# A change to a kernel

A Trainium2 kernel in raw Bass. Each change is traced through the code before it is run; then its result is given, and at the end why.

## The inputs

From the reference program:

~~~python
kernel_name = 'mk_flamingo_gated_d1_seqx_r4_583c89'
~~~

The reference program's inputs, by name, type and shape:

~~~text
x: float32 [16, 128, 1024]
ctx_4096: float32 [16, 128, 1024]
g_xattn: float32 [1]
g_ffn: float32 [1]
L0_xattn_Wq: float32 [512, 128]
L0_xattn_Wk: float32 [512, 128]
L0_xattn_Wv: float32 [512, 128]
L0_xattn_Wo: float32 [128, 512]
L0_xattn_bo: float32 [128]
L0_xattn_g: float32 [1, 128, 1]
L0_ffn_A: float32 [64, 16, 1024]
L0_ffn_B: float32 [64, 1024, 16]
L0_ffn_Wr: float32 [64, 1024]
~~~

## The kernel

This version passes the check below. Parts that the changes do not touch are left out, as marked.

~~~python
import concourse.bass as bass
from concourse import mybir
from contextlib import ExitStack
import math
def flamingo_layer(nc, x, ctx, g_xattn, g_ffn, Wq, Wk, Wv, Wo, bo, g, A, B, Wr, x2_dram, out):
    f32 = mybir.dt.float32
    f32r = mybir.dt.float32r
    i32 = mybir.dt.int32
    ALU = mybir.AluOpType
    ACT = mybir.ActivationFunctionType
    AX = mybir.AxisListType
    NB, C, N = x.shape
    HD = Wq.shape[0]
    DH = 64
    P = 128
    H = HD // DH
    CH = HD // P
    BK = N // P
    HF = N // 512
    E, R = A.shape[0], A.shape[1]
    KR = E * R
    LN_EPS = 1e-5
    MIN_SS = 1e-24
    MAGIC = 1597463007
    NEWTON = 3
    NCH = 2 + 3 * NEWTON
    NEG = -3.0e38
    def started(b):
        return not (isinstance(b, int) and b == 0)
    def wait_apart(eng, turns, *waits):
        for sem, value in waits:
            eng.wait_ge(sem, value)
        eng.sem_inc(turns, 1)
# ... lines 34 to 47 left out
    def three_pass(psum, whi, wlo, mhi, mlo, start, stop):
        nc.tensor.matmul(psum, whi, mhi, start=start, stop=False)
        nc.tensor.matmul(psum, wlo, mhi, start=False, stop=False)
        return nc.tensor.matmul(psum, whi, mlo, start=False, stop=stop)
    outer = ExitStack()
    with outer:
        def const(name, shape, dt=f32):
            return outer.enter_context(nc.sbuf_tensor(name, shape, dt))
        def osem(name):
            return outer.enter_context(nc.semaphore(name))
# ... lines 58 to 62 left out
        EARLY = 2
# ... lines 64 to 68 left out
        ps = outer.enter_context(nc.psum_tensor("ps", [P, 8, 512], f32))
        psK = ps[:, 0:2, :]
        psQ = ps[:, 2:4, :]
        psT = ps[:, 4:6, :]
        psX = ps[:, 6:8, :]
        with ExitStack() as ph:
            def sb(name, shape, dt=f32):
                return ph.enter_context(nc.sbuf_tensor(name, shape, dt))
            def sem(name):
                return ph.enter_context(nc.semaphore(name))
# ... lines 79 to 107 left out
            osb = sb("osb", [P, N])
            osq = sb("osq", [P, N])
            usb = sb("usb", [P, N])
# ... lines 111 to 139 left out
                sem("u_done"), sem("x2_done"))
            def run(eng, body):
                body(0, head=True, tail=False, late=False, ahead=True)
                body(1, head=True, tail=True, late=False, ahead=True)
                with eng.Fori(2, NB - 1) as b:
                    body(b, head=True, tail=True, late=True, ahead=True)
                body(NB - 1, head=True, tail=True, late=True, ahead=False)
                body(NB, head=False, tail=True, late=True, ahead=False)
                body(NB + 1, head=False, tail=False, late=True, ahead=False)
# ... lines 149 to 151 left out
                def load(dst, src, b, s):
                    sp.dma_start(dst, src[bass.ds(b, 1)].rearrange("o p n -> (o p) n")).then_inc(s, 16)
# ... lines 154 to 160 left out
                def body(b, head, tail, late, ahead):
                    if late:
                        wait_apart(sp, sp_turns, (x2_done, b - 1))
                        sp.dma_start(x2_dram[bass.ds(b - 2, 1)].rearrange("o p n -> (o p) n"),
                                     x2[:, :]).then_inc(x2_stored, 16)
                        if tail:
                            load(x_res[:, :], x, b - 1, xres_loaded)
                    if ahead:
                        wait_apart(sp, sp_turns, (c_T, 2 * b + 2))
                        wait_apart(sp, sp_turns, (ctx_lo, 2 * b + 2))
                        load(ctx_in[:, :], ctx, b + 1, ctx_loaded)
                        if not (isinstance(b, int) and b == NB - 2):
                            wait_apart(sp, sp_turns, (xn_done, b + 2))
                            load(x_in[:, :], x, b + 2, x_loaded)
# ... lines 175 to 187 left out
            def _(pool):
# ... lines 189 to 197 left out
                def lo_ctx(b, h):
                    pool.wait_ge(ctx_hi, 2 * b + h + 1)
                    v = slice(512 * h, 512 * h + 512)
                    nc.gpsimd.tensor_tensor(cx[1][:, v], ctx_in[:, v], cx[0][:, v].bitcast(f32),
                                            ALU.subtract).then_inc(ctx_lo, 1)
                def lo_xn(b, h):
                    pool.wait_ge(xn_hi, 2 * b + h + 1)
                    v = slice(512 * h, 512 * h + 512)
                    nc.gpsimd.tensor_tensor(xs[1][:, v], xn[:, v], xs[0][:, v].bitcast(f32),
                                            ALU.subtract).then_inc(xn_lo, 1)
                def halve(b, p):
                    pool.wait_ge(q_exp, 4 * b + p + 1)
                    if p > 1 or started(b):
                        pool.wait_ge(q_sum, 4 * b + p - 1)
                    v = qe[:, p, :].rearrange("p (h d) -> p h d", d=DH)
                    nc.gpsimd.tensor_tensor(qhalf[:, p % 2, :].rearrange("p (h d) -> p h d", d=DH // 2),
                                            v[:, :, 0:DH // 2], v[:, :, DH // 2:DH], ALU.add).then_inc(q_half, 1)
                def normalise(b, p):
                    pool.wait_ge(q_rec, 4 * b + p + 1)
                    v = qe[:, p, :].rearrange("p (h d) -> p h d", d=DH)
                    w = qrec[:, p, :].unsqueeze(2).broadcast_to([P, 2 * H, DH])
                    nc.gpsimd.tensor_tensor(v, v, w, ALU.mult).then_inc(q_norm, 1)
                def gated(b, h):
                    pool.wait_ge(rn_out, 2 * b + h + 1)
                    v = slice(512 * h, 512 * h + 512)
                    nc.gpsimd.tensor_tensor(usb[:, v], osb[:, v], usb[:, v], ALU.mult).then_inc(u_done, 1)
                def finish(b):
                    pool.wait_ge(xres_loaded, 16 * (b + 1))
                    if started(b):
                        pool.wait_ge(x2_stored, 16 * b)
                    pool.wait_ge(u_done, 2 * b + 2)
                    nc.gpsimd.tensor_tensor(x2[:, :], usb[:, :], x_res[:, :], ALU.add).then_inc(x2_done, 1)
                def body(b, head, tail, late, ahead):
                    if tail:
                        halve(b - 1, 3)
                    if head:
                        lo_xn(b, 1)
                    if tail and not head:
                        normalise(b - 1, 2)
                        normalise(b - 1, 3)
                    if late and tail:
                        gated(b - 2, 0)
                        gated(b - 2, 1)
                    if tail and head:
                        normalise(b - 1, 2)
                        normalise(b - 1, 3)
                    if late and head:
                        finish(b - 2)
                    if head:
                        halve(b, 0)
                    if tail:
                        pool.wait_ge(m_hi, b)
                        nc.gpsimd.tensor_tensor(mts[1][:, :, :], mt[:, :, :], mts[0][:, :, :].bitcast(f32),
                                                ALU.subtract).then_inc(m_lo, 1)
                    if tail and not head:
                        finish(b - 2)
                    if head:
                        normalise(b, 0)
                    if ahead:
                        lo_ctx(b + 1, 0)
                        lo_ctx(b + 1, 1)
                    if head:
                        halve(b, 1)
                        normalise(b, 1)
                    if ahead:
                        lo_xn(b + 1, 0)
                    if head:
                        halve(b, 2)
# ... lines 266 to 270 left out
            def _(act):
# ... lines 272 to 280 left out
                def norm_x(b):
                    act.wait_ge(nbias_done, b + 1)
                    nc.scalar.activation(xn[:, :], x_in[:, :], ACT.Identity, bias=nbias[:, 0:1],
                                         scale=rstd).then_inc(xn_done, 1)
                def hi_ctx(b, h):
                    act.wait_ge(ctx_loaded, 16 * (b + 1))
                    if started(b):
                        act.wait_ge(k_mm, 4 * b)
                    v = slice(512 * h, 512 * h + 512)
                    nc.scalar.activation(cx[0][:, v], ctx_in[:, v], ACT.Copy).then_inc(ctx_hi, 1)
                def hi_xn(b, h):
                    if started(b):
                        act.wait_ge(q_mm, 4 * b - 4 + 2 * h + 2)
                    act.wait_ge(xn_done, b + 1)
                    v = slice(512 * h, 512 * h + 512)
                    nc.scalar.activation(xs[0][:, v], xn[:, v], ACT.Copy).then_inc(xn_hi, 1)
                hi_ctx(0, 0)
                hi_ctx(0, 1)
                act.wait_ge(wT_done, 1)
                nc.scalar.activation(wk[0][:, :], psT[:, 0, :], ACT.Copy).then_inc(w_hi, 1)
                act.wait_ge(wT_done, 2)
                nc.scalar.activation(wq[0][:, :], psT[:, 1, :], ACT.Copy).then_inc(w_hi, 1)
                norm_x(0)
                hi_xn(0, 0)
                def exp_k(b, j):
                    act.wait_ge(k_max, 4 * b + j + 1)
                    if j == 0 and started(b):
                        act.wait_ge(k_rec, b)
                    if j >= 2 or started(b):
                        act.wait_ge(k_T, 8 * b + 2 * j - 2)
                    nc.scalar.activation(ek[:, j % 2, :].rearrange("p (a n) -> p a n", a=HF), psK,
                                         ACT.Exp, bias=kmax[:, j:j + 1],
                                         accum_out=ksum[:, j:j + 1]).then_inc(k_exp, 1)
                def exp_q(b, p):
                    act.wait_ge(q_shift, 4 * b + p + 1)
                    if started(b):
                        act.wait_ge(q_T, 8 * b + 2 * p - 6)
                    nc.scalar.activation(qe[:, p, :].rearrange("p (a n) -> p a n", a=2), psQ,
                                         ACT.Exp).then_inc(q_exp, 1)
                def hi_q(b, p):
                    for h in range(2):
                        act.wait_ge(q_T, 8 * b + 2 * p + h + 1)
                        nb = 2 * p + h
                        nc.scalar.activation(qT[0][:, :, nb * P:nb * P + P],
                                             psT[:, h, :].rearrange("p (j n) -> p j n", n=P),
                                             ACT.Copy).then_inc(q_hi, 1)
                def hi_k(b, j):
                    for h in range(2):
                        act.wait_ge(k_T, 8 * b + 2 * j + h + 1)
                        nc.scalar.activation(ekT[0][:, 4 * h:4 * h + 4, j * P:j * P + P],
                                             psT[:, h, :].rearrange("p (n d) -> p n d", d=P),
                                             ACT.Copy).then_inc(k_hi, 1)
                def out_o(b, h):
                    if h == 0 and not started(b):
                        act.wait_ge(gcol_done, 2)
                    act.wait_ge(o_mm, 2 * b + h + 1)
                    v = slice(512 * h, 512 * h + 512)
                    nc.scalar.activation(osq[:, v], psX[:, h, :], ACT.Square, bias=bo_col).then_inc(o_sq, 1)
                    nc.scalar.activation(osb[:, v], psX[:, h, :], ACT.Identity, bias=gbo[:, 0:1],
                                         scale=gcol[:, 0:1]).then_inc(o_out, 1)
                def hi_c(b, h):
                    act.wait_ge(c_T, 2 * b + h + 1)
                    nc.scalar.activation(cT[0][:, 4 * h:4 * h + 4, :], psT[:, h, :].rearrange("p (n c) -> p n c", c=P),
                                         ACT.Copy).then_inc(c_hi, 1)
                def body(b, head, tail, late, ahead):
                    if tail:
                        exp_q(b - 1, 3)
                    if not started(b):
                        hi_c(b, 0)
                        hi_c(b, 1)
                    if head:
                        hi_xn(b, 1)
                    if late and tail:
                        for h in range(2):
                            act.wait_ge(rn_mm, 2 * b - 4 + h + 1)
                            nc.scalar.activation(usb[:, 512 * h:512 * h + 512], psT[:, h, :],
                                                 ACT.Copy).then_inc(rn_out, 1)
                    if tail:
                        act.wait_ge(kc_mm, b)
                        nc.scalar.activation(kc[0][:, :], psX[:, 0, :], ACT.Copy).then_inc(kc_hi, 1)
                    if head:
                        if started(b):
                            hi_c(b, 0)
                            hi_c(b, 1)
                        else:
                            act.wait_ge(g_loaded, 64)
                            nc.scalar.activation(gates[:, :], g_raw[:, 0:2], ACT.Tanh).then_inc(tanh_done, 1)
                            act.wait_ge(wT_done, 3)
                            nc.scalar.activation(woT[:, :, :].rearrange("p a b -> p (a b)"), psX[:, 0, :],
                                                 ACT.Copy).then_inc(w_hi, 1)
                        exp_q(b, 0)
                        exp_k(b, 1)
                    if tail:
                        hi_q(b - 1, 1)
                        act.wait_ge(m_scaled, 2 * b)
                        nc.scalar.activation(mts[0][:, :, :], mt[:, :, :], ACT.Copy).then_inc(m_hi, 1)
                    if ahead:
                        act.wait_ge(xn_lo, 2 * b + 2)
                        norm_x(b + 1)
                    if head:
                        hi_k(b, 0)
                        exp_k(b, 2)
                    if head:
                        exp_q(b, 1)
                    if tail:
                        hi_q(b - 1, 2)
                    if ahead:
                        hi_ctx(b + 1, 0)
                        hi_ctx(b + 1, 1)
                    if head:
                        if not started(b):
                            act.wait_ge(fold_done, 1)
                            for par in range(2):
                                nc.scalar.activation(wvo[0][:, :, par * P:par * P + P],
                                                     psX[:, par, :].rearrange("p (j o) -> p j o", o=P),
                                                     ACT.Copy, scale=DH ** -0.5).then_inc(fold_hi, 1)
                        hi_k(b, 1)
                        exp_k(b, 3)
                    if tail:
                        hi_q(b - 1, 3)
                        out_o(b - 1, 0)
                    if head:
                        exp_q(b, 2)
# ... lines 404 to 409 left out
                    if head:
                        hi_q(b, 0)
                    if tail:
                        out_o(b - 1, 1)
# ... lines 414 to 418 left out
            def _(dve):
                NS = HF + 2
                def stats(b):
                    dve.wait_ge(x_loaded, 16 * (b + 1))
                    for h in range(HF):
                        nc.vector.bn_stats(bn[:, h, :], x_in[:, 512 * h:512 * h + 512]).then_inc(stats_step, 1)
                    wait_apart(dve, dve_turns, (stats_step, NS * b + HF), *([(nbias_done, b)] if started(b) else []))
                    nc.vector.bn_aggr(mv[:, :], bn[:, :, :].rearrange("p a b -> p (a b)")).then_inc(stats_step, 1)
                    dve.wait_ge(stats_step, NS * b + HF + 1)
                    nc.vector.tensor_scalar(root_s[:, BK:BK + 1], mv[:, 1:2], LN_EPS, None, ALU.add).then_inc(stats_step, 1)
                def roots(run, norms, var):
                    cols = slice(0 if norms is not None else BK, BK + 1 if var is not None else BK)
                    if norms is not None:
                        dve.wait_ge(ss_mm, norms + 1)
                        nc.vector.tensor_scalar(root_s[:, 0:BK], psX[:, 1, 0:BK], MIN_SS, None,
                                                ALU.max).then_inc(ss_read, 1)
                        dve.wait_ge(ss_read, norms + 1)
                    if var is not None:
                        dve.wait_ge(stats_step, NS * (var + 1))
                    for k in range(NCH):
                        if k == 1 and var is not None and started(var):
                            dve.wait_ge(xn_done, var)
                        rsqrt_step(dve, k, root_y[:, cols], root_t[:, cols], root_s[:, cols], root_step, NCH * run)
                    if var is not None:
                        dve.wait_ge(root_step, NCH * (run + 1))
                        nc.vector.scalar_tensor_tensor(nbias[:, :], mv[:, 0:1], -1.0, rstd, ALU.mult,
                                                       ALU.mult).then_inc(nbias_done, 1)
                stats(0)
                for n, w in enumerate((wk, wq)):
                    if n == 1:
                        roots(0, None, 0)
                    dve.wait_ge(w_hi, n + 1)
                    nc.vector.tensor_tensor(w[1][:, :], psT[:, n, :], w[0][:, :].bitcast(f32),
                                            ALU.subtract).then_inc(w_lo, 1)
                def max_k(b, j):
                    dve.wait_ge(k_mm, 4 * b + j + 1)
                    nc.vector.tensor_reduce(kmax[:, j:j + 1], psK, axis=AX.XY, op=ALU.max,
                                            negate=True).then_inc(k_max, 1)
                def max_q(b, p):
                    dve.wait_ge(q_mm, 4 * b + p + 1)
                    nc.vector.tensor_reduce(qmax[:, p % 2, :], psQ.rearrange("p a (h d) -> p (a h) d", d=DH),
                                            axis=AX.X, op=ALU.max, negate=True).then_inc(q_max, 1)
                def sum_q(b, p):
                    dve.wait_ge(q_half, 4 * b + p + 1)
                    nc.vector.tensor_reduce(qsum[:, p, :], qhalf[:, p % 2, :].rearrange("p (h d) -> p h d", d=DH // 2),
                                            axis=AX.X, op=ALU.add).then_inc(q_sum, 1)
                    dve.wait_ge(q_sum, 4 * b + p + 1)
                    nc.vector.reciprocal(qrec[:, p, :], qsum[:, p, :]).then_inc(q_rec, 1)
                def lo_q(b, p, h):
                    dve.wait_ge(q_hi, 8 * b + 2 * p + h + 1)
                    v = slice((2 * p + h) * P, (2 * p + h + 1) * P)
                    nc.vector.tensor_tensor(qT[1][:, :, v], psT[:, h, :].rearrange("p (j n) -> p j n", n=P),
                                            qT[0][:, :, v].bitcast(f32), ALU.subtract).then_inc(q_lo, 1)
                def lo_k(b, j, h):
                    dve.wait_ge(k_hi, 8 * b + 2 * j + h + 1)
                    n, w = slice(4 * h, 4 * h + 4), slice(j * P, j * P + P)
                    nc.vector.tensor_tensor(ekT[1][:, n, w], psT[:, h, :].rearrange("p (n d) -> p n d", d=P),
                                            ekT[0][:, n, w].bitcast(f32), ALU.subtract).then_inc(k_lo, 1)
                def lo_c(b, h):
                    dve.wait_ge(c_hi, 2 * b + h + 1)
                    n = slice(4 * h, 4 * h + 4)
                    nc.vector.tensor_tensor(cT[1][:, n, :], psT[:, h, :].rearrange("p (n c) -> p n c", c=P),
                                            cT[0][:, n, :].bitcast(f32), ALU.subtract).then_inc(c_lo, 1)
                def finish_last(b):
                    dve.wait_ge(xres_loaded, 16 * (b + 1))
                    dve.wait_ge(x2_stored, 16 * b)
                    for h in range(2):
                        v = slice(512 * h, 512 * h + 512)
                        dve.wait_ge(rn_mm, 2 * b + h + 1)
                        nc.vector.tensor_tensor(usb[:, v], osb[:, v], psT[:, h, :], ALU.mult).then_inc(u_done, 1)
                        dve.wait_ge(u_done, 2 * b + h + 1)
                        last = nc.vector.tensor_tensor(x2[:, v], usb[:, v], x_res[:, v], ALU.add)
                    last.then_inc(x2_done, 1)
                def scale_m(b, par):
                    dve.wait_ge(m_mm, b + 1)
                    dve.wait_ge(k_rec, b + 1)
                    v = psX.rearrange("p a (c w) -> p (a c) w", w=2 * P)
                    r = slice(DH * par, DH * par + DH)
                    nc.vector.tensor_tensor(mt[r, :, :], v[r, :, par * P:par * P + P],
                                            krec[r, :].unsqueeze(2).broadcast_to([DH, CH, P]),
                                            ALU.mult).then_inc(m_scaled, 1)
                def body(b, head, tail, late, ahead):
                    if not started(b):
                        max_q(b, 0)
                        lo_c(b, 0)
                        lo_c(b, 1)
                    if ahead:
                        stats(b + 1)
                    if late or ahead:
                        roots(b + 1, b - 2 if late else None, b + 1 if ahead else None)
                    if late and not tail:
                        finish_last(b - 2)
                    if tail:
                        sum_q(b - 1, 2)
                        sum_q(b - 1, 3)
                    if head and started(b):
                        max_q(b, 0)
                    if tail:
                        dve.wait_ge(kc_hi, b)
                        nc.vector.tensor_tensor(kc[1][:, :], psX[:, 0, :], kc[0][:, :].bitcast(f32),
                                                ALU.subtract).then_inc(kc_lo, 1)
                    if head:
                        if started(b):
                            lo_c(b, 0)
                            lo_c(b, 1)
                        max_k(b, 1)
                    if tail and not head:
                        lo_q(b - 1, 1, 0)
                        lo_q(b - 1, 1, 1)
                    if tail:
                        scale_m(b - 1, 0)
                        scale_m(b - 1, 1)
                    if tail and head:
                        lo_q(b - 1, 1, 0)
                        lo_q(b - 1, 1, 1)
                    if head:
                        max_q(b, 1)
                        max_k(b, 2)
                        lo_k(b, 0, 0)
                        lo_k(b, 0, 1)
                        sum_q(b, 0)
                    if tail:
                        lo_q(b - 1, 2, 0)
                        lo_q(b - 1, 2, 1)
                    if head:
                        max_k(b, 3)
                        max_q(b, 2)
                        lo_k(b, 1, 0)
                        lo_k(b, 1, 1)
                        if not started(b):
                            dve.wait_ge(tanh_done, 1)
                            nc.vector.scalar_tensor_tensor(gcol[:, :], g_raw[:, 2:3], math.sqrt(C), gates[:, 0:1],
                                                           ALU.mult, ALU.mult).then_inc(gcol_done, 1)
                            dve.wait_ge(gcol_done, 1)
                            nc.vector.tensor_tensor(gbo[:, :], gcol[:, :], g_raw[:, 3:4],
                                                    ALU.mult).then_inc(gcol_done, 1)
                            dve.wait_ge(fold_hi, 2)
                            for par in range(2):
                                nc.vector.scalar_tensor_tensor(wvo[1][:, :, par * P:par * P + P],
                                                               psX[:, par, :].rearrange("p (j o) -> p j o", o=P),
                                                               DH ** -0.5,
                                                               wvo[0][:, :, par * P:par * P + P].bitcast(f32),
                                                               ALU.mult, ALU.subtract).then_inc(fold_lo, 1)
                    if tail:
                        lo_q(b - 1, 3, 0)
# ... lines 564 to 567 left out
                    if ahead:
                        max_k(b + 1, 0)
                    if head:
                        sum_q(b, 1)
# ... lines 572 to 581 left out
            def _(pe):
# ... lines 583 to 588 left out
                def transpose_wo():
                    pe.wait_ge(wvo_loaded, 32)
                    for j in range(CH):
                        last = nc.tensor.transpose(psX[:, 0, j * P:j * P + P], wstage[:, 3, j, :], ident[:, :])
                    last.then_inc(wT_done, 1)
                def fold_weights():
                    pe.wait_ge(w_hi, 3)
                    for par in range(2):
                        r = slice(DH * par, DH * par + DH)
                        for j in range(CH):
                            last = nc.tensor.matmul(psX[:, par, j * P:j * P + P], wstage[r, 2, j, :],
                                                    woT[r, j, :], start=True, stop=True)
                    last.then_inc(fold_done, 1)
                def free_T(task, h):
                    if task is None:
                        return
                    kind, b, n = task
                    if kind == "c":
                        pe.wait_ge(c_lo, 2 * b + h + 1)
                    if kind == "k":
                        pe.wait_ge(k_lo, 8 * b + 2 * n + h + 1)
                    if kind == "q":
                        pe.wait_ge(q_lo, 8 * b + 2 * n + h + 1)
                    if kind == "r":
                        pe.wait_ge(rn_out, 2 * b + h + 1)
                def mm_k(b, j):
# ... lines 615 to 625 left out
                    last.then_inc(k_mm, 1)
                def mm_q(b, p):
                    if p % 2 == 0:
                        pe.wait_ge(xn_lo, 2 * b + p // 2 + 1)
                    if p > 0:
                        pe.wait_ge(q_exp, 4 * b + p)
                    elif started(b):
                        pe.wait_ge(q_exp, 4 * b)
                    for h in range(2):
                        w = slice(P * (2 * p + h), P * (2 * p + h) + P)
                        last = three_pass(psQ[:, h, :], xs[0][:, w], xs[1][:, w], wq[0][:, :], wq[1][:, :],
                                          True, True)
                    last.then_inc(q_mm, 1)
                def shift_q(b, p):
                    pe.wait_ge(q_max, 4 * b + p + 1)
                    for h in range(2):
                        m = qmax[:, p % 2, h * H:h * H + H].unsqueeze(2).broadcast_to([P, H, DH])
                        last = nc.tensor.matmul(psQ[:, h, :], ident_r[:, :], m, start=False, stop=True,
                                                skip_group_check=True)
                    last.then_inc(q_shift, 1)
                def tr_c(b, before):
                    for h in range(2):
                        free_T(before, h)
                        for n in range(4):
                            w = (4 * h + n) * P
                            last = nc.tensor.transpose(psT[:, h, n * P:n * P + P], ctx_in[:, w:w + P], ident[:, :])
                        last.then_inc(c_T, 1)
                def tr_k(b, j, before):
                    pe.wait_ge(k_exp, 4 * b + j + 1)
                    for h in range(2):
                        free_T(before, h)
                        for n in range(4):
                            w = (4 * h + n) * P
                            last = nc.tensor.transpose(psT[:, h, n * P:n * P + P], ek[:, j % 2, w:w + P], ident[:, :])
                        last.then_inc(k_T, 1)
                def tr_q(b, p, before):
                    pe.wait_ge(q_norm, 4 * b + p + 1)
                    for h in range(2):
                        free_T(before, h)
                        for j in range(CH):
                            w = h * HD + j * P
                            last = nc.tensor.transpose(psT[:, h, j * P:j * P + P], qe[:, p, w:w + P], ident[:, :])
                        last.then_inc(q_T, 1)
# ... lines 669 to 681 left out
                def fold(b):
                    pe.wait_ge(kc_lo, b + 1)
                    if started(b):
                        pe.wait_ge(ss_read, b)
                    for j in range(CH):
                        w = slice(P * j, P * j + P)
                        last = three_pass(psX[:, j // 2, (j % 2) * 2 * P:(j % 2) * 2 * P + 2 * P],
                                          kc[0][:, w], kc[1][:, w], wvo[0][:, j, :], wvo[1][:, j, :], True, True)
                    last.then_inc(m_mm, 1)
                def output(b, h, chunks):
                    if h == 0:
                        pe.wait_ge(m_lo, b + 1)
                    if chunks[0] == 0:
                        pe.wait_ge(q_lo, 8 * b + 4 * h + 4)
                    v = slice(512 * h, 512 * h + 512)
                    for j in chunks:
                        last = three_pass(psX[:, h, :], mts[0][:, j, :], mts[1][:, j, :], qT[0][:, j, v],
                                          qT[1][:, j, v], j == 0, j == CH - 1)
                    if chunks[-1] == CH - 1:
                        last.then_inc(o_mm, 1)
                def square_norms(b):
                    pe.wait_ge(ones_ready, 1)
                    pe.wait_ge(o_sq, 2 * b + 2)
                    pe.wait_ge(o_out, 2 * b + 2)
                    for n in range(BK):
                        last = nc.tensor.matmul(psX[:, 1, n:n + 1], osq[:, n * P:n * P + P], ones[:, :],
                                                start=True, stop=True)
                    last.then_inc(ss_mm, 1)
                def spread_norms(b, before):
                    pe.wait_ge(root_step, NCH * (b + 4))
                    for h in range(2):
                        free_T(before, h)
                        for n in range(4):
                            dst = psT[:, h, n * P:n * P + P]
                            col = 4 * h + n
                            last = nc.tensor.matmul(dst, root_y[:, col:col + 1].broadcast_to([P, P]), ident[:, :],
                                                    start=True, stop=True)
                        last.then_inc(rn_mm, 1)
                def early_weights():
                    pe.wait_ge(k_exp, 4 * NB)
                    pe.wait_ge(q_exp, 4 * NB)
                    for t in range(EARLY):
                        pe.wait_ge(st_loaded[t], 16)
                        for h in range(2):
                            for n in range(4):
                                last = nc.tensor.transpose(ps[:, 2 * t + h, n * P:n * P + P],
                                                           stage[:, t, (4 * h + n) * P:(4 * h + n + 1) * P],
                                                           ident[:, :])
                            last.then_inc(w_T, 1)
                def body(b, head, tail, late, ahead):
# ... lines 732 to 739 left out
                    if head:
# ... lines 741 to 744 left out
                        mm_q(b, 0)
                    if late and not tail:
                        early_weights()
                    if late:
# ... lines 749 to 751 left out
                    if head:
# ... lines 753 to 755 left out
                        shift_q(b, 0)
                    if tail and head:
                        fold(b - 1)
                    if tail:
                        tr_q(b - 1, 1, next(turn))
                    if tail and not head:
                        fold(b - 1)
                    if head:
                        mm_q(b, 1)
                        mm_k(b, 2)
                        tr_k(b, 0, next(turn))
                    if tail and head:
                        output(b - 1, 0, range(CH // 2))
                    if head:
                        shift_q(b, 1)
                        if not started(b):
                            fold_weights()
                    if tail:
                        tr_q(b - 1, 2, next(turn))
                    if head:
                        mm_k(b, 3)
                        mm_q(b, 2)
                        tr_k(b, 1, next(turn))
                    if tail and head:
                        output(b - 1, 0, range(CH // 2, CH))
                    if head:
                        shift_q(b, 2)
                    if tail:
                        tr_q(b - 1, 3, next(turn))
                    if ahead:
                        mm_k(b + 1, 0)
                    if head:
                        tr_k(b, 2, next(turn))
                    if tail:
                        if not head:
                            output(b - 1, 0, range(CH))
                        output(b - 1, 1, range(CH))
                    if head:
                        tr_q(b, 0, next(turn))
                        mm_q(b, 3)
                        tr_k(b, 3, next(turn))
                    if tail:
                        square_norms(b - 1)
                    if head:
                        shift_q(b, 3)
                pe.wait_ge(w_lo, 1)
                mm_k(0, 0)
                run(pe, body)
        ffn_phase(nc, ident, gates, ps, stage, st_loaded, w_T, EARLY, x2_stored, x2_first, x2_loaded, started, wait_apart, rsqrt_step,
                  three_pass, A, B, Wr, x2_dram, out)
def load_weight_rows(sp, t, A, B, stage, st_loaded, b_ready, w_T):
    E, R, D = A.shape
    P = 128
    EC, KC, ND = P // R, E * R // P, D // P
    slots = len(st_loaded)
    if t >= slots:
        before = t - slots
        if before < KC:
            sp.wait_ge(w_T, 2 * before + 2)
        else:
            k = before - KC
            sp.wait_ge(b_ready[k % 2], k // 2 + 1)
    slot = stage[:, t % slots, :]
    if t < KC:
        sp.dma_start(slot, A.rearrange("(k e) r d -> k (e r) d", e=EC)[t]).then_inc(st_loaded[t % slots], 16)
    else:
        sp.dma_start(slot.rearrange("p (e w) -> p e w", e=EC),
                     B.rearrange("(k e) (p d) r -> k p e (d r)", e=EC, d=ND)[t - KC]
                     ).then_inc(st_loaded[t % slots], 16)
def ffn_phase(nc, ident, gates, ps, stage, st_loaded, w_T, early, x2_stored, x2_first, x2_loaded, started, wait_apart, rsqrt_step,
# ... lines 826 to 828 left out
    ALU = mybir.AluOpType
    ACT = mybir.ActivationFunctionType
    AX = mybir.AxisListType
    NB, T, D = out.shape
    E, R = A.shape[0], A.shape[1]
    KR = E * R
    P = 128
    DC = D // P
    KC = KR // P
    EC = E // KC
    SCALING = 32.0 / R
    LN_EPS = 1e-5
    NEWTON, NCH = 3, 11
    NEG = -3.0e38
    ND = D // P
    SLOTS = 4
    with ExitStack() as ph:
        def sb(name, shape, dt=f32):
            return ph.enter_context(nc.sbuf_tensor(name, shape, dt))
        def sem(name):
            return ph.enter_context(nc.semaphore(name))
        NSTG = len(st_loaded)
# ... lines 851 to 874 left out
        gsum = sb("gsum", [P, 1])
        grec = sb("grec", [P, 1])
        gate = sb("gate", [P, E])
        dve_turns = sem("dve2_turns")
        wr_loaded, wr_T, wr_done = sem("wr_loaded"), sem("wr_T"), sem("wr_done")
        w_hi, w_lo, gf_done = sem("w2_hi"), sem("w2_lo"), sem("gf_done")
        b_ready = [sem("b_ready0"), sem("b_ready1")]
        out_stored = [sem("out_stored0"), sem("out_stored1")]
        stats_step, newton_step, nb_done, y_done = (
            sem("stats2_step"), sem("newton2_step"), sem("nb2_done"), sem("y_done"))
        y_T, y_full, y_hi, y_lo = sem("y_T"), sem("y_full"), sem("y_hi"), sem("y_lo")
        sc_mm, top_step, sc_exp = sem("sc_mm"), sem("top_step"), sem("sc_exp")
        h_mm, hg_done, h_T, h_hi, h_lo = (
            sem("h_mm"), sem("hg_done"), sem("h_T"), sem("h_hi"), sem("h_lo"))
        f_mm, res_done = sem("f_mm"), sem("res_done")
        psH, psF, psY, psG, psS = ps[:, 0:2, :], ps[:, 2:4, :], ps[:, 4:6, :], ps[:, 6, :], ps[:, 7, 0:E]
        TOP = 11
        def bank_of(u):
            return u % 4 if u < 2 * KC else (2, 3, 6)[(u - 2 * KC) % 3]
        def weight_part(part, t, h):
            bank = ps[:, bank_of(2 * t + h), :]
            if t < KC:
                return (aT[part][:, 4 * h:4 * h + 4, t * P:t * P + P], bank.rearrange("p (n r) -> p n r", r=P))
            dst = bT[part][:, t - KC, :].rearrange("p (q d) -> p q d", d=ND)[:, :, 4 * h:4 * h + 4]
            return dst, bank.rearrange("p (n q) -> p q n", q=P)
        def reorder(copy, k):
            return copy(b_stage[:, k % 2, :].rearrange("p (d e r) -> p e d r", e=EC, d=ND),
                        stage[:, (KC + k) % NSTG, :].rearrange("p (e d r) -> p e d r", e=EC, d=ND)
                        ).then_inc(b_ready[k % 2], 1)
        block = ph.enter_context(nc.Block())
        @block.sync
        def _(sp):
            def load(b, slot):
                sp.dma_start(x2b[slot],
                             x2_dram[bass.ds(b, 1)].rearrange("o p n -> (o p) n")).then_inc(x2_loaded[slot], 16)
            for t in range(NSTG + early, 2 * KC):
                load_weight_rows(sp, t, A, B, stage, st_loaded, b_ready, w_T)
# ... lines 912 to 920 left out
            def group(i, last):
                for j in range(SLOTS):
                    b = SLOTS * i + j
                    sp.wait_ge(res_done, 2 * b + 2)
                    sp.dma_start(out[bass.ds(b, 1)].rearrange("o p n -> (o p) n"),
                                 res[:, j % 2, :]).then_inc(out_stored[j % 2], 16)
                    if not last:
                        load(b + SLOTS, j)
            with sp.Fori(0, NB // SLOTS - 1) as i:
# ... lines 930 to 934 left out
        def _(pool):
            def lo_y(b):
                for h in range(2):
                    n = slice(4 * h, 4 * h + 4)
                    pool.wait_ge(y_hi, 2 * b + h + 1)
                    nc.gpsimd.tensor_tensor(yT[1][:, n, :], yf[:, n, :], yT[0][:, n, :].bitcast(f32),
                                            ALU.subtract).then_inc(y_lo, 1)
            t = KC + 1
            pool.wait_ge(st_loaded[t % NSTG], 16 * (t // NSTG + 1))
            reorder(nc.gpsimd.tensor_copy, 1)
            lo_y(0)
            with pool.Fori(1, NB) as b:
                lo_y(b)
        @block.tensor
        def _(pe):
            def weight(t):
                if t < KC:
                    pe.wait_ge(st_loaded[t % NSTG], 16 * (t // NSTG + 1))
                else:
                    k = t - KC
                    pe.wait_ge(b_ready[k % 2], k // 2 + 1)
                for h in range(2):
                    u = 2 * t + h
                    ahead = 4 if t < KC else min(3, u - 2 * KC + 1)
                    if u >= ahead:
                        pe.wait_ge(w_lo, u - ahead + 1)
                    for n in range(4):
                        m = 4 * h + n
                        if t < KC:
                            src = stage[:, t % NSTG, m * P:m * P + P]
                        else:
                            src = b_stage[:, k % 2, m * P:m * P + P]
                        last = nc.tensor.transpose(ps[:, bank_of(u), n * P:n * P + P], src, ident[:, :])
                    last.then_inc(w_T, 1)
            def tr_y(b):
                pe.wait_ge(y_done, b + 1)
                for h in range(2):
                    if started(b):
                        pe.wait_ge(y_full, 2 * b - 2 + h + 1)
                    for n in range(4):
                        w = (4 * h + n) * P
                        last = nc.tensor.transpose(psY[:, h, n * P:n * P + P], y[:, w:w + P], ident[:, :])
                    last.then_inc(y_T, 1)
            def scores(b):
                pe.wait_ge(y_full, 2 * b + 2)
                if started(b):
                    pe.wait_ge(top_step, TOP * (b - 1) + 1)
                for m in range(DC):
                    last = nc.tensor.matmul(psS, yf[:, m, :], wrT[:, m, :], start=m == 0, stop=m == DC - 1)
                last.then_inc(sc_mm, 1)
            def up(b, g, chunks):
                if g == 0 and chunks[0] == 0:
                    pe.wait_ge(y_lo, 2 * b + 2)
                if started(b):
                    pe.wait_ge(hg_done, 2 * b - 2 + g + 1)
                v = slice(512 * g, 512 * g + 512)
                for m in chunks:
                    last = three_pass(psH[:, g, :], yT[0][:, m, :], yT[1][:, m, :], aT[0][:, m, v], aT[1][:, m, v],
                                      m == 0, m == DC - 1)
                if chunks[-1] == DC - 1:
                    last.then_inc(h_mm, 1)
            def tr_h(b, g):
                pe.wait_ge(hg_done, 2 * b + g + 1)
                if g == 1 or started(b):
                    pe.wait_ge(h_lo, 2 * b + g)
                else:
                    pe.wait_ge(w_lo, 4 * KC)
                for n in range(4):
                    w = (4 * g + n) * P
                    last = nc.tensor.transpose(psG[:, n * P:n * P + P], hg[:, w:w + P], ident[:, :])
                last.then_inc(h_T, 1)
            def down(b):
                for part in range(2):
                    pe.wait_ge(h_lo, 2 * b + part + 1)
                    for g in range(2):
                        if part == 0 and started(b):
                            pe.wait_ge(res_done, 2 * b - 2 + g + 1)
                        v = slice(512 * g, 512 * g + 512)
                        for m in range(KC // 2 * part, KC // 2 * (part + 1)):
                            last = three_pass(psF[:, g, :], hT[0][:, m, :], hT[1][:, m, :], bT[0][:, m, v],
                                              bT[1][:, m, v], m == 0, m == KC - 1)
                        if part == 1:
                            last.then_inc(f_mm, 1)
            def body(b, nxt):
                if started(b):
                    up(b, 0, range(DC))
                if nxt:
                    tr_y(b + 1)
                tr_h(b, 0)
                if started(b):
                    up(b, 1, range(DC))
                if nxt:
                    scores(b + 1)
                tr_h(b, 1)
                down(b)
# ... lines 1030 to 1054 left out
            def hi_weight(t):
                for h in range(2):
                    act.wait_ge(w_T, 2 * t + h + 1)
                    dst, src = weight_part(0, t, h)
                    nc.scalar.activation(dst, src, ACT.Copy).then_inc(w_hi, 1)
            def normalise(b, slot):
                act.wait_ge(nb_done, b + 1)
                if started(b):
                    act.wait_ge(y_T, 2 * b)
                nc.scalar.activation(y[:, :], x2b[slot], ACT.Identity, bias=nb1[:, 0:1],
                                     scale=y1[:, 0:1]).then_inc(y_done, 1)
            def full_y(b):
                if started(b):
                    act.wait_ge(sc_mm, b)
                    act.wait_ge(y_lo, 2 * b)
                for h in range(2):
                    act.wait_ge(y_T, 2 * b + h + 1)
                    nc.scalar.activation(yf[:, 4 * h:4 * h + 4, :],
                                         psY[:, h, :].rearrange("p (n c) -> p n c", c=P),
                                         ACT.Copy).then_inc(y_full, 1)
            def hi_y(b):
                act.wait_ge(y_full, 2 * b + 2)
                if started(b):
                    act.wait_ge(h_mm, 2 * b)
                for h in range(2):
                    n = slice(4 * h, 4 * h + 4)
                    nc.scalar.activation(yT[0][:, n, :], yf[:, n, :], ACT.Copy).then_inc(y_hi, 1)
            def hi_h(b, g):
                act.wait_ge(h_T, 2 * b + g + 1)
                nc.scalar.activation(hT[0][:, 4 * g:4 * g + 4, :], psG.rearrange("p (n c) -> p n c", c=P),
                                     ACT.Copy).then_inc(h_hi, 1)
            def exp_scores(b):
                act.wait_ge(top_step, TOP * b + 3)
                nc.scalar.activation(ex[:, :], sc[:, :], ACT.Exp, bias=neg_top[:, 0:1]).then_inc(sc_exp, 1)
            def body(b, slot, nxt, nxt2):
                if nxt:
                    full_y(b + 1)
                hi_h(b, 0)
                hi_h(b, 1)
                if nxt:
                    hi_y(b + 1)
                    exp_scores(b + 1)
                if nxt2:
                    normalise(b + 2, (slot + 2) % SLOTS)
# ... lines 1099 to 1120 left out
        def _(dve):
            def lo_weight(t, h):
                dve.wait_ge(w_hi, 2 * t + h + 1)
                dst, src = weight_part(1, t, h)
                hi, _ = weight_part(0, t, h)
                nc.vector.tensor_tensor(dst, src, hi.bitcast(f32), ALU.subtract).then_inc(w_lo, 1)
            def reorder_rows(k):
                t = KC + k
                dve.wait_ge(st_loaded[t % NSTG], 16 * (t // NSTG + 1))
                if k >= 2:
                    dve.wait_ge(w_T, 2 * (t - 2) + 2)
                reorder(nc.vector.tensor_copy, k)
            NS = 4
            def stats_step_of(b, slot, uses, k):
# ... lines 1135 to 1138 left out
                elif k == 1:
                    wait_apart(dve, dve_turns, (stats_step, NS * b + 2), *([(y_done, b)] if started(b) else []))
                    nc.vector.bn_aggr(mv[:, :], bn[:, :, :].rearrange("p a b -> p (a b)")).then_inc(stats_step, 1)
                elif k == 2:
# ... lines 1143 to 1148 left out
                else:
                    dve.wait_ge(newton_step, NCH * (b + 1))
                    nc.vector.scalar_tensor_tensor(nb1[:, :], mv[:, 0:1], -1.0, y1[:, :], ALU.mult,
                                                   ALU.mult).then_inc(nb_done, 1)
            STEPS = NCH + 4
            def stats(b, slot, uses):
                for k in range(STEPS):
                    stats_step_of(b, slot, uses, k)
# ... lines 1157 to 1193 left out
            def route(b):
                for k in range(TOP):
                    route_step(b, k)
            def gated(b, g):
                dve.wait_ge(top_step, TOP * (b + 1))
                dve.wait_ge(h_mm, 2 * b + g + 1)
                if started(b):
                    dve.wait_ge(h_T, 2 * b - 1 + g)
                n = 512 // R
                nc.vector.tensor_tensor(hg[:, 512 * g:512 * g + 512].rearrange("p (e r) -> p e r", r=R),
                                        psH[:, g, :].rearrange("p (e r) -> p e r", r=R),
                                        gate[:, n * g:n * g + n].unsqueeze(2).broadcast_to([P, n, R]),
                                        ALU.mult).then_inc(hg_done, 1)
            def lo_h(b, g):
                dve.wait_ge(h_hi, 2 * b + g + 1)
                nc.vector.tensor_tensor(hT[1][:, 4 * g:4 * g + 4, :], psG.rearrange("p (n c) -> p n c", c=P),
                                        hT[0][:, 4 * g:4 * g + 4, :].bitcast(f32),
                                        ALU.subtract).then_inc(h_lo, 1)
            def result(b, slot, stores):
                for g in range(2):
                    dve.wait_ge(f_mm, 2 * b + g + 1)
                    if g == 0 and started(stores):
                        dve.wait_ge(out_stored[slot % 2], 16 * stores)
                    v = slice(512 * g, 512 * g + 512)
                    nc.vector.scalar_tensor_tensor(res[:, slot % 2, v], psF[:, g, :], gf[:, 0:1], x2b[slot][:, v],
                                                   ALU.mult, ALU.add).then_inc(res_done, 1)
            def body(i, slot, nxt, nxt2):
                b = SLOTS * i + slot
                gated(b, 0)
                lo_h(b, 0)
                if nxt2 and started(b):
                    stats(b + 2, (slot + 2) % SLOTS, i + (slot + 2) // SLOTS)
                gated(b, 1)
                lo_h(b, 1)
                if not started(b):
                    stats(b + 2, 2, 0)
                if nxt:
                    route(b + 1)
                result(b, slot, 2 * i + slot // 2)
# ... lines 1233 to 1257 left out
_INS = ["x", "ctx_4096", "g_xattn", "g_ffn", "L0_xattn_Wq", "L0_xattn_Wk", "L0_xattn_Wv", "L0_xattn_Wo",
        "L0_xattn_bo", "L0_xattn_g", "L0_ffn_A", "L0_ffn_B", "L0_ffn_Wr"]
def kernel(**inputs):
# ... lines 1261 to 1266 left out
    for name in _INS:
        a = _np.ascontiguousarray(inputs[name])
        arrays[f"in_{name}"] = a
        args.append(nc.dram_tensor(f"in_{name}", a.shape, _mybir.dt.from_np(a.dtype), kind="ExternalInput").ap())
    shape = tuple(inputs["x"].shape)
    scratch = nc.dram_tensor("x2_scratch", shape, _mybir.dt.float32, kind="Internal").ap()
    out = nc.dram_tensor("out_0", shape, _mybir.dt.float32, kind="ExternalOutput").ap()
# ... lines 1274 to 1277 left out
~~~

## The check

Each version is built for the chip and then run in the instruction-level simulator with its race detector on. The run must end, and the outputs must be finite and agree with the reference within bounds. A version can fail by a data race, a semaphore race, a deadlock, NaN or inf, wrong values, a read of memory that it has not written, or a refusal by the build. The simulator fills memory that was never written with NaN and refuses most reads of bytes that still belong to an earlier tile.

## Change 1, to the kernel above

~~~diff
--- before.py
+++ after.py
@@ -372,6 +372,8 @@
                         exp_k(b, 1)
                     if tail:
                         hi_q(b - 1, 1)
+                        if not head:
+                            hi_q(b - 1, 2)
                         act.wait_ge(m_scaled, 2 * b)
                         nc.scalar.activation(mts[0][:, :, :], mt[:, :, :], ACT.Copy).then_inc(m_hi, 1)
                     if ahead:
@@ -382,7 +384,7 @@
                         exp_k(b, 2)
                     if head:
                         exp_q(b, 1)
-                    if tail:
+                    if tail and head:
                         hi_q(b - 1, 2)
                     if ahead:
                         hi_ctx(b + 1, 0)
@@ -480,12 +482,13 @@
                     nc.vector.tensor_tensor(cT[1][:, n, :], psT[:, h, :].rearrange("p (n c) -> p n c", c=P),
                                             cT[0][:, n, :].bitcast(f32), ALU.subtract).then_inc(c_lo, 1)
                 def finish_last(b):
+                    halves = [slice(512 * h, 512 * h + 512) for h in range(2)]
+                    for h, v in enumerate(halves):
+                        dve.wait_ge(rn_mm, 2 * b + h + 1)
+                        nc.vector.tensor_tensor(usb[:, v], osb[:, v], psT[:, h, :], ALU.mult).then_inc(u_done, 1)
                     dve.wait_ge(xres_loaded, 16 * (b + 1))
                     dve.wait_ge(x2_stored, 16 * b)
-                    for h in range(2):
-                        v = slice(512 * h, 512 * h + 512)
-                        dve.wait_ge(rn_mm, 2 * b + h + 1)
-                        nc.vector.tensor_tensor(usb[:, v], osb[:, v], psT[:, h, :], ALU.mult).then_inc(u_done, 1)
+                    for h, v in enumerate(halves):
                         dve.wait_ge(u_done, 2 * b + h + 1)
                         last = nc.vector.tensor_tensor(x2[:, v], usb[:, v], x_res[:, v], ALU.add)
                     last.then_inc(x2_done, 1)
@@ -499,9 +502,10 @@
                                             ALU.mult).then_inc(m_scaled, 1)
                 def body(b, head, tail, late, ahead):
                     if not started(b):
-                        max_q(b, 0)
                         lo_c(b, 0)
                         lo_c(b, 1)
+                        max_q(b, 0)
+                        max_k(b, 1)
                     if ahead:
                         stats(b + 1)
                     if late or ahead:
@@ -521,7 +525,7 @@
                         if started(b):
                             lo_c(b, 0)
                             lo_c(b, 1)
-                        max_k(b, 1)
+                            max_k(b, 1)
                     if tail and not head:
                         lo_q(b - 1, 1, 0)
                         lo_q(b - 1, 1, 1)
@@ -791,8 +795,11 @@
                             output(b - 1, 0, range(CH))
                         output(b - 1, 1, range(CH))
                     if head:
+                        if not started(b):
+                            mm_q(b, 3)
                         tr_q(b, 0, next(turn))
-                        mm_q(b, 3)
+                        if started(b):
+                            mm_q(b, 3)
                         tr_k(b, 3, next(turn))
                     if tail:
                         square_norms(b - 1)
@@ -890,7 +897,7 @@
         psH, psF, psY, psG, psS = ps[:, 0:2, :], ps[:, 2:4, :], ps[:, 4:6, :], ps[:, 6, :], ps[:, 7, 0:E]
         TOP = 11
         def bank_of(u):
-            return u % 4 if u < 2 * KC else (2, 3, 6)[(u - 2 * KC) % 3]
+            return u % 4 if u < 2 * KC else (6, 2, 3)[(u - 2 * KC) % 3]
         def weight_part(part, t, h):
             bank = ps[:, bank_of(2 * t + h), :]
             if t < KC:
@@ -955,8 +962,8 @@
                     pe.wait_ge(b_ready[k % 2], k // 2 + 1)
                 for h in range(2):
                     u = 2 * t + h
-                    ahead = 4 if t < KC else min(3, u - 2 * KC + 1)
-                    if u >= ahead:
+                    ahead = 4 if t < KC else 3
+                    if u >= ahead and u != 2 * KC:
                         pe.wait_ge(w_lo, u - ahead + 1)
                     for n in range(4):
                         m = 4 * h + n
~~~

### Trace

1. Hunks in order.
- H1/H2, ScalarE `body`: on trip NB (`tail`, no `head`) `hi_q(b-1, 2)` moves ahead of the `m_scaled` wait and the `mts[0]` copy. Touches psT banks 4-5, `qT[0]`, q_T, q_hi, m_hi.
- H3, `finish_last`: both multiplies into `usb` move ahead of the `xres_loaded` and `x2_stored` waits. Touches `usb`, `osb`, psT, rn_mm, u_done.
- H4/H5, VectorE trip 0: the order becomes `lo_c`, `lo_c`, `max_q(0,0)`, `max_k(0,1)`, all before `stats(1)`. Touches psT, psQ, psK, `kmax[:,1]`, c_hi, q_mm, k_mm.
- H6, TensorE trip 0: `mm_q(0,3)` moves before `tr_q(0,0)`. Touches psQ, q_exp, q_norm.
- H7, `bank_of`: the B-weight units use banks 6,2,3 instead of 2,3,6.
- H8, `weight`: `ahead` is 3 for t ≥ KC, and there is no `w_lo` wait at u = 2KC.

2. H1/H2, trip b = NB. Does ScalarE now block on something that needs `m_hi`?
- ScalarE order: `hi_q(NB-1,1)`, `hi_q(NB-1,2)`, wait `m_scaled ≥ 2NB`, copy.
- `hi_q(NB-1,2)` needs `tr_q(NB-1,2)`.
- TensorE order without `head`: `tr_q(.,1)`, `fold`, `tr_q(.,2)`, `tr_q(.,3)`, `output`. Only `output` waits on `m_lo`, and it comes last.
- `tr_q(.,2)` waits on `q_norm ≥ 4(NB-1)+3` and on `free_T`, which is q_lo of p=1. GpSimd issues `normalise(b-1,2)` and `normalise(b-1,3)` before its `m_hi` wait. VectorE issues `lo_q(b-1,1,*)` before `scale_m` when `not head`.
- `scale_m` needs `m_mm` from `fold`, which precedes `tr_q(.,2)`.
- No cycle forms. q_hi still counts in the order p=1, p=2, p=3.

3. H3, b = NB-1, run in VectorE trip NB+1. Are the multiplies safe without the two DMA waits in front?
- They write `usb`. The last reader of `usb` is GpSimd `finish(NB-2)` in trip NB, which raises x2_done to NB-1.
- The old `x2_stored ≥ 16(NB-1)` wait implied this, since the store waits on `x2_done ≥ b-1`. That wait now comes after the writes, so another chain is needed.
- GpSimd trip NB order: the `mts[1]` subtract (m_lo), then `finish(NB-2)` (`if tail and not head`). So `finish(NB-2)` is issued after the m_lo increment.
- The multiplies wait on `rn_mm ≥ 2b+h+1`. That comes from `spread_norms(NB-1)`, behind `root_step`, `ss_mm`, `square_norms`, `o_out`, `o_mm`, `output` and `m_lo ≥ NB`. The chain starts at m_lo and never passes through x2_done.

4. Is there another path from `finish(NB-2)` into VectorE or TensorE?
- After `finish(NB-2)` GpSimd has nothing more: `head` and `ahead` are false, and in trip NB+1 `late and head` and `tail and not head` are both false. Its only signal is x2_done, which is waited on by SP alone.
- SP in trip NB: wait `x2_done ≥ NB-1`, store, then `load(x_res, NB-1)`.
- TensorE trip NB+1 runs `early_weights()` before the `late` block. It waits `st_loaded[t] ≥ 16` for t = 0, 1.
- The lines that issue those weight loads on SP are left out. If SP issued them after trip NB's `x2_done` wait they would close the hazard. The printed SP `body` holds no such load, and the early transposes rely only on `k_exp` and `q_exp ≥ 4NB`.
- VectorE `roots(NB+2, NB-1, None)` waits only on ss_mm, ss_read and root_step.
- On the printed lines, the VectorE write of `usb[:, 0:512]` and the GpSimd read of `usb[:, :]` in `finish(NB-2)` are unordered.
- `finish(NB-2)` also waits on `xres_loaded ≥ 16(NB-1)` and `x2_stored ≥ 16(NB-2)`, so it can be held by DMAs while the chain of step 3 goes on. This is a write-after-read race on SBUF.

5. The remaining accesses in H3.
- `osb` is written by `out_o(NB-1,*)`, which `o_out ≥ 2b+2` in `square_norms` puts ahead of rn_mm.
- u_done: the GpSimd increments up to 2(NB-1) come from `gated(NB-2,*)`, which precede the m_lo subtract in GpSimd's queue. VectorE's increments come behind m_lo. These values stay 2NB-1 and 2NB. GpSimd's wait `u_done ≥ 2NB-2` in `finish(NB-2)` is no longer ordered ahead of those VectorE increments either, a weaker sibling of step 4.
- The adds into `x2` still follow both DMA waits.

6. H4/H5, trip 0. Does `max_k(0,1)` need anything VectorE now does later?
- It waits `k_mm ≥ 2`, from `mm_k(0,1)`. The waits in `mm_k` and its place in the TensorE `body` are left out.
- psK reuse needs `exp_k(0,0)`, and so `max_k(0,0)`, which lies before the body.
- ScalarE trip 0: `hi_c`, `hi_c`, `hi_xn(0,1)`, tanh, woT, `exp_q(0,0)`, `exp_k(0,1)`. None waits on `stats(1)` or `nbias_done ≥ 2`; `norm_x(1)` comes afterwards.
- `lo_c(0,*)` needs only c_hi, the first items on ScalarE.
- k_max still counts j=0, then j=1. No printed line closes a cycle here.

7. H6, trip 0.
- `mm_q(0,3)` waits `q_exp ≥ 3`, from `exp_q(0,2)`, which needs `shift_q(0,2)`, issued earlier on TensorE.
- On ScalarE `exp_q(0,2)` precedes `hi_q(0,0)`. Before it stand `hi_k(0,1)` and `exp_k(0,3)`, fed by `tr_k(0,1)` and `mm_k(0,3)`, both earlier. `hi_ctx(1,*)` waits `k_mm ≥ 4`, also earlier.
- psQ is free once q_exp reaches 3, so this move is clean.

8. H7/H8. `ahead = 4` and four banks imply units u = 0…2KC-1 on banks u % 4. Take KC = 8, so 2KC = 16: u=14 is on bank 2 and u=15 on bank 3.
- u=16, bank 6, no wait: bank 6 has no earlier weight unit. Its phase-one use as psX is in the earlier block, and the block boundary is left out. Any router-weight transpose before it (1030-1054) is left out too.
- u=17, bank 2, waits `w_lo ≥ 15`: this covers unit 14. `lo_weight` waits on w_hi, so the ScalarE read is done as well.
- u=18, bank 3, waits `w_lo ≥ 16`: covers unit 15.
- u=19, bank 6, waits `w_lo ≥ 17`: covers unit 16. Each later unit waits for the one three back, on the same bank.
- The last unit, u=31, has offset 15, bank 6; u=30 is on bank 3 and u=29 on bank 2. `tr_h(0,0)` writes psG (bank 6) behind `w_lo ≥ 4KC`. `down(0)` writes psF (banks 2-3) behind h_lo, and so behind `tr_h(0,0)`.
- The printed rotation is consistent; whether bank 6 has an unseen user at u=16 cannot be read.

9. Weighing. H1/H2, H6 and the bank rotation close on quoted waits. H4/H5 shows no cycle in the printed lines. H3 removes the only printed ordering between GpSimd's read of `usb` in `finish(NB-2)` and VectorE's write of `usb` in `finish_last`. The missing order is structural, although in time the write comes long after the read. An unseen SP weight load behind `x2_done` could close it through `early_weights`. The semaphore side effect on u_done ranks below. The forecast is a data race on `usb` at the end of the first phase.

Verdict before the run: it fails with a data race (chance of passing: 36 in 100).

### Result

The version failed with a data race.

~~~text
RaceCondition: Single-core race (core 0)
WRITE(usb) without proper synchronization with prior op READ(usb) which is Pool instruction #262, but this WRITE is only synchronized with Pool instructions through #261.
Prior Instruction I-352 :  PL TensorTensor wait:S[u_done]>=30 out=[dt.float32@x2_set:[[1024, 128], [1, 1024]]] in=[dt.float32@usb_set:[[1024, 128], [1, 1024]], dt.float32@x_res_set:[[1024, 128], [1, 1024]]] op=AluOpType.add  update:S[x2_done]++1
Current Instruction I-1450 : DVE TensorTensor wait:S[rn_mm]>=31 out=[dt.float32@usb_set:[[1024, 128], [1, 512]]] in=[dt.float32@osb_set:[[1024, 128], [1, 512]], dt.float32@ps_set+2048:[[4096, 128], [1, 512]]] op=AluOpType.mult  update:S[u_done]++1
~~~

## Trying a fix

Step 4 found it. The READ is `finish(14)` on GpSimd (`u_done` at 30, so `NB` is 16); the WRITE is the first multiply of `finish_last(15)` (`rn_mm` at 31). VectorE must see that read end; its signal `x2_done`, at 15, supplies this without waiting for the DMAs that H3 moved back.

~~~diff
--- before.py
+++ after.py
@@ -484,4 +484,5 @@
                 def finish_last(b):
                     halves = [slice(512 * h, 512 * h + 512) for h in range(2)]
+                    dve.wait_ge(x2_done, b)
                     for h, v in enumerate(halves):
                         dve.wait_ge(rn_mm, 2 * b + h + 1)
~~~

The wait for `x2_done` at 15 puts both `usb` multiplies, and their `u_done` increments, after the read in `finish(14)`. That instruction needs nothing from VectorE's trip `NB + 1`, so no cycle forms, and VectorE's own `x2_done` increment comes after the wait. No space or count changes. The remaining risk is a fault that this race hid, most likely bank 6 at unit 16, ahead of which lines of the second phase are left out. Chance of passing: 82 in 100.

The patched version passed the check.

The run confirms that the one wait orders the pair, and no other fault showed; the patched version was not run on a chip. It cures the fault and keeps every hunk, none of which was tested alone. It gives up only the overlap of the two multiplies with `finish(14)`. Moving the `xres_loaded` wait back above them would also order the pair, but would hold them for that load.

## Why change 1 failed

The rule behind the message: a wait orders a write after another engine's read only when its chain runs through the completion of that read, or of a later compute instruction or an explicit drain in the same queue. `finish` signals only `x2_done`, and on the printed lines of the failing version only SP waits on it.

In the kernel before the change, the multiplies stood behind `dve.wait_ge(xres_loaded, 16 * (b + 1))` and `dve.wait_ge(x2_stored, 16 * b)`, whose last counted DMAs SP issues after its `x2_done` wait.

The Trainium skill's "Trainium Architecture — The Big Picture" states that engines synchronize only through semaphores, so on a chip a late `finish(14)` could read overwritten `usb`; how often is not known, as it was not run there.

The trace in hindsight. Steps 3 and 4 decided it: they named the lost `x2_stored` wait, showed that the `rn_mm` chain stops at `m_lo`, and gave the pair the message reports.

Step 4 left open whether an unseen SP weight load orders the pair through `early_weights`; the message shows it does not. Step 4 also says that the early transposes rely only on `k_exp` and `q_exp`, but `early_weights` waits on `st_loaded` too. Step 5 was wrong to rank `u_done` as a weaker sibling of the race: an increment that a wait does not count is also safe when it is ordered after the increments that the wait counted, and VectorE's increments follow those of `gated(14,*)` through `m_lo`. The remark in step 9 that the write comes long after the read in time rests on no printed line. Steps 6 and 8 rested on left-out lines; the patched version keeps those hunks and passes, which settles them for the simulator only.

To carry over. When a write is hoisted above a wait that seems to guard another buffer, list what that wait implied through its producer's own waits, and check that the last reader of the written buffer on another engine is still covered. A chain that ends at the instruction before that reader does not cover it.
